# A change to a kernel

A Trainium2 kernel in raw Bass. Each change is traced through the code before it is run; then its result is given, and at the end why.

## The inputs

From the reference program:

~~~python
kernel_name = 'mk_vit_tower_cls_d1_tok_img1024_r4_167cc9'
~~~

The reference program's inputs, by name, type and shape:

~~~text
x: float32 [32, 3, 96, 96]
cls_tok: float32 [1, 1, 256]
L0_tok_W: float32 [768, 256]
L0_tok_b: float32 [256]
L0_tok_cls_token: float32 [1, 1, 256]
L0_tok_pos_emb: float32 [37, 256]
L0_attn_qkv_w: float32 [768, 256]
L0_attn_qkv_b: float32 [768]
L0_attn_o_w: float32 [256, 256]
L0_attn_o_b: float32 [256]
L0_attn_q_norm_w: float32 [16]
L0_attn_q_norm_b: float32 [16]
L0_attn_k_norm_w: float32 [16]
L0_attn_k_norm_b: float32 [16]
L0_ffn_w_gate: int32 [768, 256]
L0_ffn_w_up: int32 [768, 256]
L0_ffn_w_down: int32 [256, 768]
~~~

## The kernel

This version passes the check below. Parts that the changes do not touch are left out, as marked.

~~~python
from contextlib import ExitStack
import concourse.bass as bass
from concourse import mybir
from concourse.alu_op_type import AluOpType as ALU
ACT = mybir.ActivationFunctionType
F32 = mybir.dt.float32
F16 = mybir.dt.float16
I32 = mybir.dt.int32
AX = mybir.AxisListType
P = 128
BANK = 512
IMAGES, CH, SIDE, PATCH = 32, 3, 96, 16
GRID = SIDE // PATCH
EMB = 256
KE = EMB // P
TOK = GRID * GRID + 2
TABLE = TOK + 2
FEAT = CH * PATCH * PATCH
KF = FEAT // P
HALF = PATCH // 2
GI = 3
GT = GI * TOK
NG = -(-IMAGES // GI)
LAST_ROWS = (IMAGES - GI * (NG - 1)) * TOK
XIMG = 16
XROWS = XIMG * GRID
XTILES = IMAGES // XIMG
HEADS, HD = 16, 16
QKV = 3 * EMB
SIDE_HEADS = P // TOK
CH_HEADS = P // HD
BLOCKS = GI * KE * SIDE_HEADS
# ... lines 33 to 37 left out
MT = HID // P
# ... lines 39 to 44 left out
NEWTON_TURNS = 3
FFN_SLOT = 3
NEWTON_OPS = 3 * NEWTON_TURNS + 1
# ... lines 48 to 50 left out
class Group:
    def __init__(self, i, c):
        self.n = 2 * i + c
        self.buf = c % 2
        self.turn = i + c // 2
        self.real = not isinstance(self.n, int) or 0 <= self.n < NG
# ... lines 57 to 60 left out
        self.real = not known or 0 <= self.n < NCH
# ... lines 62 to 66 left out
def vit_kernel(nc, x, cls_tok, w_emb, b_emb, cls_token, pos_emb, qkv_w, qkv_b, o_w, o_b,
               qn_w, qn_b, kn_w, kn_b, w_gate, w_up, w_down, out):
    with ExitStack() as ctx:
# ... lines 70 to 75 left out
        xrow = sb("xrow", [P, XTILES, CH, PATCH, GRID, PATCH])
        xcut = sb("xcut", [P, CH, 2, GRID, HALF * PATCH])
        xpt = sb("xpt", [P, KF, (NG + 1) * GI, TOK])
        xs = sb("xs", [P, 2, KF, GT])
# ... lines 80 to 92 left out
        par = sb("par", [P, SIDE_HEADS ** 2])
        qln = sb("qln", [P, 3, SIDE_HEADS])
        kln = sb("kln", [P, 3, SIDE_HEADS])
# ... lines 96 to 104 left out
        qk = sb("qk", [P, 2, 2 * EMB])
        sq = sb("sq", [P, 2 * EMB])
# ... lines 107 to 112 left out
        qh = sb("qh", [P, KE, GI, SIDE_HEADS, TOK])
        kh = sb("kh", [P, KE * SIDE_HEADS, GT])
# ... lines 115 to 130 left out
        wraw = xrow.rearrange("p t c a w b -> p t (c a w b)")[:, 0].bitcast(I32).rearrange("p (n e) -> p n e", n=3)
        w16 = sb("w16", [P, 3, MT * EMB], F16)
# ... lines 133 to 141 left out
        score_ps = ctx.enter_context(nc.psum_tensor("score_ps", [P, SB, BANK], F32))
        spare_ps = ctx.enter_context(nc.psum_tensor("spare_ps", [P, 2, BANK], F32))
        gu_ps, acc_ps = spare_ps[:, 0], spare_ps[:, 1]
        ptq_ps0, ptq_ps1, out_ps, emb_ps = bank("ptq_ps0"), bank("ptq_ps1"), bank("out_ps"), bank("emb_ps")
        x_banks = [score_ps[:, 0], score_ps[:, 1], spare_ps[:, 0], spare_ps[:, 1]]
        x_loaded = [[sem(f"x_loaded{t}_{c}") for c in range(CH)] for t in range(XTILES)]
        wemb_loaded, wqkv_loaded, wo_loaded = sem("wemb_loaded"), sem("wqkv_loaded"), sem("wo_loaded")
        ffn_loaded = [sem(f"ffn_loaded{i}") for i in range(3)]
# ... lines 150 to 155 left out
        means_done, bmeans_done, qln_ready = sem("means_done"), sem("bmeans_done"), sem("qln_ready")
# ... lines 157 to 159 left out
        xcut_ready = [sem(f"xcut_ready{t}") for t in range(XTILES)]
        xt_done, xt_evac_act, xt_evac_dve = sem("xt_done"), sem("xt_evac_act"), sem("xt_evac_dve")
# ... lines 162 to 167 left out
        h_ready, stats1_done, mv1_done, ve1_done = sem("h_ready"), sem("stats1_done"), sem("mv1_done"), sem("ve1_done")
        rstd1_done, xn1_done = sem("rstd1_done"), sem("xn1_done")
        res_ready, x1t_evac = sem("res_ready"), sem("x1t_evac")
        qk_ready, v_ready, sq_done, ss_done = sem("qk_ready"), sem("v_ready"), sem("sq_done"), sem("ss_done")
        newton_done = sem("newton_done")
        ve_qk_done, rstd_qk_done, qkn_done, qkt_evac = sem("ve_qk_done"), sem("rstd_qk_done"), sem("qkn_done"), sem("qkt_evac")
# ... lines 174 to 177 left out
        rstd2_done, xn2_done, x2hi_done, x2lo_done = sem("rstd2_done"), sem("xn2_done"), sem("x2hi_done"), sem("x2lo_done")
        w16_ready, fwt_done, fwt_evac = sem("w16_ready"), sem("fwt_done"), sem("fwt_evac")
        gu_free, gu_done, tanh_done, gated_done = sem("gu_free"), sem("gu_done"), sem("tanh_done"), sem("gated_done")
        hhi_done, hlo_done, down_done = sem("hhi_done"), sem("hlo_done"), sem("down_done")
        acc_free, y_stored = sem("acc_free"), sem("y_stored")
        out_rows = out.rearrange("b t e -> (b t) e")
        FW_SETS = MT * KE
# ... lines 185 to 190 stand in the diff
        W_BATCHES = (QKV // P) * KE // 4 + KE * KE // 4
        AHEAD = 2
        LOOP_SLOT = FFN_SLOT + 2
        steady = (NG - AHEAD - LOOP_SLOT) // 2
        assert LOOP_SLOT + 2 * steady == NG - AHEAD and NCH * CG == NG + 1
        g0, g1, g2 = (Group(0, n) for n in range(3))
# ... lines 197 to 203 left out
            return tail_tile(c, m) % TAIL_RING if in_tail(c, m) else m % RING
        def gu_bank(c, m):
            return (emb_ps, gu_ps, score_ps[:, 1], ptq_ps0)[tail_tile(c, m) % TAIL_RING] if in_tail(c, m) else gu_ps
        def x2_bank(g):
            return ptq_ps1 if isinstance(g.n, int) and g.n >= g9.n else out_ps
        def acc_bank(c):
# ... lines 210 to 221 stand in the diff
        def xs_turns(g):
            return g.turn - (FIRST_XS + (g.buf - FIRST_XS) % 2) // 2 + 1
        def ffn_batches(w):
            return range(w * FW_SETS // FW_BATCH, (w + 1) * FW_SETS // FW_BATCH)
        def slots(eng, run_slot):
            for s in range(LOOP_SLOT):
                run_slot(0, s)
            with eng.Fori(0, steady) as i:
# ... lines 230 to 239 left out
        def kh_slots(j):
            second = SIDE_HEADS + (j + 1) % SIDE_HEADS
# ... lines 242 to 248 left out
        def x_turned(n):
            return x_bank(n)[:, 0:XT_WP * XROWS].rearrange("p (wp b hp) -> p wp b hp", wp=XT_WP, b=XIMG)
        def x_patches(n):
            t, f, w0 = n // XT_BATCHES, n % XT_BATCHES // (GRID // XT_WP), n % (GRID // XT_WP) * XT_WP
            tokens = xpt[:, f, t * XIMG:(t + 1) * XIMG, 2:TOK]
            return tokens.rearrange("p b (hp wp) -> p wp b hp", wp=GRID)[:, w0:w0 + XT_WP]
        block = ctx.enter_context(nc.Block())
        @block.sync
        def _(sp):
# ... lines 258 to 277 left out
            sp.wait_ge(xcut_ready[0], KF)
            for n, w in enumerate((w_gate, w_up)):
                sp.dma_start(wraw[:, n].rearrange("p (t k) -> p t k", t=MT), w.rearrange("(t p) k -> p t k", p=P)).then_inc(ffn_loaded[n], 16)
            sp.dma_start(wraw[:, 2].rearrange("p (t k) -> p t k", t=KE), w_down.rearrange("(t p) k -> p t k", p=P)).then_inc(ffn_loaded[2], 16)
            def move_v(g):
                if not g.real:
                    return
                count = g.n + 1
                sp.wait_ge(v_ready, count)
                sp.wait_ge(v2_free, count)
                for im in range(GI):
                    for hp in range(2):
                        sp.dma_start(v2[hp * TOK:(hp + 1) * TOK, g.buf, im, hp * HD:(hp + 1) * HD], vt[im * TOK:(im + 1) * TOK, g.buf, hp]).then_inc(v_moved[g.buf], 16)
            def slot(i, s):
                move_v(Group(i, s + 1))
            move_v(g0)
# ... lines 294 to 302 left out
        def _(pool):
# ... lines 304 to 329 left out
            def residual(g):
                if not g.real:
                    return
                pool.wait_ge(h_ready, g.n + 1)
                nc.gpsimd.tensor_tensor(h2[0:GT, g.n], h_emb[0:GT, g.buf], bo[0:GT], ALU.add).then_inc(res_ready, 1)
            def rstd_of_tokens(g):
                if not g.real:
                    return
                pool.wait_ge(ve1_done, g.n + 1)
                nc.gpsimd.tensor_tensor(rstd1[0:GT, g.buf:g.buf + 1], ve1[0:GT, g.buf:g.buf + 1],
                                        mhalf[0:GT], ALU.pow).then_inc(rstd1_done, 1)
# ... lines 341 to 348 left out
                pool.wait_ge(h2_ready, g.n + 1)
                nc.gpsimd.tensor_copy(h2[0:GT, g.n], hcur[0:GT]).then_inc(h2_kept, 1)
            def norm_qk(g):
                if not g.real:
                    return
                pool.wait_ge(rstd_qk_done, g.n + 1)
# ... lines 355 to 360 stand in the diff
                pool.wait_ge(rsum_done, g.n + 1)
                view = prob[0:GT, g.buf]
                nc.gpsimd.tensor_tensor(view, view, rsum[0:GT, g.buf].unsqueeze(2).to_broadcast([GT, BLOCKS, TOK]),
                                        ALU.mult).then_inc(probs_ready, 1)
            def low_hidden(c, m):
                if not c.real:
                    return
                n, T = c.n * MT + m, CG * GT
                pool.wait_ge(hhi_done, n + 1)
# ... lines 370 to 377 stand in the diff
                if first:
                    low_hidden(c, 0)
                    norm_probs(Group(i, s))
                    low_hidden(c, 1)
                    rstd_of_residual(Group(i, s - 1))
                    keep_residual(Group(i, s - 1))
# ... lines 384 to 389 left out
                    keep_residual(Group(i, s - 1))
            for g in (g0, g1):
                rstd_of_tokens(g)
                residual(g)
            for f in range(ACT_CUTS, KF):
                pool.wait_ge(x_loaded[1][f // 2], 16)
# ... lines 396 to 401 stand in the diff
            norm_probs(g9)
            low_hidden(c3, 1)
            rstd_of_residual(g8)
            keep_residual(g8)
            low_hidden(c3, 2)
            low_hidden(c3, 3)
# ... lines 408 to 414 left out
            low_hidden(c4, 1)
            keep_residual(g10)
            for m in range(2, MT):
                low_hidden(c4, m)
            for m in range(c5.tiles):
                low_hidden(c5, m)
# ... lines 421 to 428 stand in the diff
                        pe.wait_ge(xcut_pool_ready, f + 1 - ACT_CUTS)
                    for w0 in range(0, GRID, XT_WP):
                        n = t * XT_BATCHES + f * (GRID // XT_WP) + w0 // XT_WP
                        x_bank_free(pe, n)
                        for w in range(XT_WP):
                            mm = pe.transpose(x_bank(n)[:, w * XROWS:(w + 1) * XROWS], xcut[0:XROWS, f // 2, f % 2, w0 + w],
                                              ident[0:XROWS, 0:XROWS])
                        mm.then_inc(xt_done, 1)
# ... lines 437 to 447 left out
            turn_x(0)
            pe.wait_ge(table_loaded, 16 * 4)
            pe.wait_ge(sel_ready, 1)
            pe.matmul(out_ps[0:GT, 0:EMB], row_sel[:], row_table[:], start=True, stop=True).then_inc(tok_turned, 1)
            pe.wait_ge(wemb_loaded, 32)
            def embed(g):
                if not g.real:
                    return
# ... lines 456 to 466 stand in the diff
                    features = xpt[:, f, g.n * GI:(g.n + 1) * GI].rearrange("p b t -> p (b t)") if embedded_from_xpt(g) else xs[:, g.buf, f]
                    mm = pe.matmul(emb_bank(g)[0:GT, 0:EMB], features, wemb[:, f // 2, f % 2], start=(f == 0), stop=(f == KF - 1))
                mm.then_inc(emb_done, 1)
            def turn_xn1(g):
                if not g.real:
                    return
                pe.wait_ge(xn1_done, g.n + 1)
                if emb_bank(g) is not emb_ps and positive(g.n - 1):
                    pe.wait_ge(qkt_evac, QKT_EVACS * (g.n - 1))
                for k in range(KE):
                    mm = pe.transpose(emb_ps[:, k * GT:(k + 1) * GT], xn1[0:GT, g.buf, k * P:(k + 1) * P], ident[0:GT, 0:GT])
                mm.then_inc(x1t_done, 1)
            def project_qk(g):
# ... lines 480 to 484 left out
                elif g.n == 2:
                    pe.wait_ge(wt_evac, W_BATCHES)
                for k in range(KE):
                    mm = pe.matmul(ptq_ps0[0:GT], x1t[:, g.buf, k], wqkv[:, k, 0:2 * EMB], start=(k == 0), stop=(k == KE - 1))
                mm.then_inc(qk_done, 1)
            def project_v(g):
                if not g.real:
                    return
                for k in range(KE):
                    mm = pe.matmul(ptq_ps1[0:GT, 0:EMB], x1t[:, g.buf, k], wqkv[:, k, 2 * EMB:QKV], start=(k == 0), stop=(k == KE - 1))
                mm.then_inc(v_done, 1)
            def turn_qk(g):
                if not g.real:
                    return
                pe.wait_ge(qkn_done, g.n + 1)
                if g.real and (not isinstance(g.n, int) or g.n + 1 < NG):
                    pe.wait_ge(x1t_evac, g.n + 2)
                for k in range(2 * KE):
                    mm = pe.transpose(emb_ps[:, k * GT:(k + 1) * GT], qk[0:GT, g.buf, k * P:(k + 1) * P], ident[0:GT, 0:GT])
                mm.then_inc(qkt_done, 1)
            def scores(g):
                if not g.real:
                    return
                pe.wait_ge(qkt_evac, QKT_EVACS * (g.n + 1))
                if positive(g.n):
                    pe.wait_ge(sub_done, g.n)
                for a in range(KE):
                    for im in range(GI):
                        bank, at = divmod((im * KE + a) * SIDE_HEADS, BLOCKS // SB)
                        mm = pe.matmul(score_ps[0:GT, bank, at * TOK:(at + SIDE_HEADS) * TOK],
                                       qh[:, a, im].rearrange("p i q -> p (i q)"),
                                       kh[:, a * SIDE_HEADS:(a + 1) * SIDE_HEADS, im * TOK:(im + 1) * TOK], start=True, stop=True)
                mm.then_inc(scores_done, 1)
            def turn_probs(g):
                if not g.real:
                    return
                pe.wait_ge(probs_ready, g.n + 1)
                if not isinstance(g.n, int) or g.n + 2 < NG:
                    pe.wait_ge(qk_ready, g.n + 3)
                    pe.wait_ge(v_ready, g.n + 3)
                for w in range(BLOCKS // 2):
                    im, of_im = divmod(w, SIDE_HEADS)
# ... lines 527 to 530 left out
                    src = prob[0:rows, g.buf, 2 * w:2 * w + 2].rearrange("p b k -> p (b k)")
# ... lines 532 to 534 left out
            def attend(g):
# ... lines 536 to 538 left out
                pe.wait_ge(v_moved[g.buf], 16 * 2 * GI * (g.turn + 1))
# ... lines 540 to 544 left out
                for a in range(KE):
                    for im in range(GI):
                        for c in range(NPAIR // KE):
                            at = im * PT_IM + (a * (NPAIR // KE) + c) * TOK
                            mm = pe.matmul(out_ps[c * 32:(c + 1) * 32, a * GT + im * TOK:a * GT + (im + 1) * TOK],
                                           v2[:, g.buf, im, :, a * (NPAIR // KE) + c],
# ... lines 551 to 569 left out
            def gate_up(c, m):
# ... lines 571 to 578 left out
                elif tail_tile(c, m) < TAIL_RING:
# ... lines 580 to 608 left out
            def slot(i, s):
                c, first = Chunk(i, s), s % 2 == 1
                if s > 0:
                    embed(Group(i, s + 2))
                if first:
                    down(Chunk(i, s - 2), 5)
                if not first:
                    down(c, 1)
                    gate_up(c, 3)
                    down(c, 2)
                if s > FFN_SLOT:
                    turn_xn2(Group(i, s - 2))
                turn_probs(Group(i, s - 1))
                scores(Group(i, s))
                if s <= FFN_SLOT:
                    turn_xn2(Group(i, s - 2))
# ... lines 625 to 631 stand in the diff
                if s <= FFN_SLOT:
                    turn_qk(Group(i, s + 1))
                project_qk(Group(i, s + 2))
                if s > FFN_SLOT:
                    turn_qk(Group(i, s + 1))
                gate_up(c, 1 if first else 5)
                project_v(Group(i, s + 2))
                down(c, 0 if first else 4)
                project_out(Group(i, s - 1))
                if first:
# ... lines 642 to 651 stand in the diff
                        w, n = divmod(b * FW_BATCH + q, FW_SETS)
                        src = w16[:, w, n * P:(n + 1) * P]
                        mm = pe.transpose(spare_ps[:, b % 2].bitcast(F16)[:, q * P:(q + 1) * P], src, ident16[:])
                    mm.then_inc(fwt_done, 1)
            embed(g0)
            pe.wait_ge(tok_added, 1)
            embed(g1)
            turn_xn1(g0)
            pe.wait_ge(wt_evac, 4)
            pe.wait_ge(qkv_w_centred, KE)
            project_qk(g0)
            project_v(g0)
            turn_xn1(g1)
            embed(g2)
            pe.wait_ge(qk_ready, 1)
# ... lines 667 to 678 stand in the diff
            down(c2, 5)
            turn_probs(g8)
            gate_up(c3, 0)
            attend(g8)
            turn_qk(g10)
            gate_up(c3, 1)
            project_out(g8)
# ... lines 686 to 713 left out
            for m in range(c5.tiles):
                down(c4, m + 2)
                gate_up(c5, m)
            down(c4, 5)
            for m in range(c5.tiles):
                down(c5, m)
# ... lines 720 to 726 stand in the diff
                for f in features:
                    act.wait_ge(x_loaded[t][f // 2], 16)
                    act.wait_ge(xt_done, XT_BATCHES * (t - 1) + 2 * (f + 1))
                    nc.scalar.copy(xcut_at(f), half_patches(t, f)).then_inc(xcut_ready[t], 1)
            def load_xs(g):
# ... lines 732 to 739 stand in the diff
            for m in range(4):
                act.wait_ge(wt_done, m + 1)
                src = (ptq_ps0, ptq_ps1)[m % 2]
                if m % 2 == 0:
                    cp = nc.scalar.copy(wqkv[:, m // 2, 0:3 * P], src[:, 0:3 * P])
                else:
                    nc.scalar.copy(wqkv[:, m // 2, 3 * P:4 * P], src[:, 0:P])
# ... lines 747 to 753 stand in the diff
                if positive(g.n):
                    act.wait_ge(v2_free, g.n + 2)
                for b in range(2):
                    act.wait_ge(pt_done, 2 * g.n + b + 1)
                    cols = slice(PT_SPLIT) if b == 0 else slice(PT_SPLIT, GI * PT_IM)
                    nc.scalar.copy(pt[:, cols], (ptq_ps0, ptq_ps1)[b][0:PAIR, 0:(PT_SPLIT, GI * PT_IM - PT_SPLIT)[b]]).then_inc(pt_evac, 1)
            def exponentials(g):
                if not g.real:
                    return
                act.wait_ge(sub_done, g.n + 1)
                view = prob[0:GT, g.buf].rearrange("p b k -> p (b k)")
                nc.scalar.activation(view, view, ACT.Exp, scale=float(HD) ** -0.5).then_inc(exp_done, 1)
# ... lines 766 to 772 left out
            def evac_x1t(g):
                if not g.real:
                    return
                act.wait_ge(x1t_done, g.n + 1)
                nc.scalar.copy(x1t[:, g.buf], emb_ps[:, 0:KE * GT].rearrange("p (k t) -> p k t", k=KE)).then_inc(x1t_evac, 1)
            def evac_kt(g, copies):
                if not g.real:
                    return
                for c in copies:
                    act.wait_ge(qkt_done, g.n + 1)
                    nc.scalar.activation(kh[:, kh_slots(c)], emb_ps[:, KE * GT:2 * KE * GT].rearrange("p (a t) -> p a t", a=KE),
                                         ACT.Identity, bias=kln[:, 2, c:c + 1], scale=kln[:, 1, c:c + 1]).then_inc(qkt_evac, 1)
            def evac_qt(g, copies):
                if not g.real:
                    return
                for c in copies:
                    act.wait_ge(qkt_done, g.n + 1)
                    nc.scalar.activation(qh[:, :, :, c], emb_ps[:, 0:KE * GT].rearrange("p (a i t) -> p a i t", a=KE, i=GI),
                                         ACT.Identity, bias=qln[:, 2, c:c + 1], scale=qln[:, 1, c:c + 1]).then_inc(qkt_evac, 1)
            def squares(g):
                if not g.real:
                    return
                act.wait_ge(qk_ready, g.n + 1)
                if positive(g.n):
                    act.wait_ge(ss_done, g.n)
                nc.scalar.activation(sq[0:GT], qk[0:GT, g.buf], ACT.Square).then_inc(sq_done, 1)
# ... lines 799 to 815 left out
            def slot(i, s):
                c, first = Chunk(i, s), s % 2 == 1
                load_xs(Group(i, s + 3))
                if not first:
                    tanh_gate(c, 3)
                high_x2(Group(i, s - 2))
                evac_pt(Group(i, s - 1))
                if not first:
# ... lines 824 to 835 stand in the diff
                    high_hidden(c, 0 if first else 4)
                    evac_ot(Group(i, s - 1))
                    evac_kt(Group(i, s + 1), range(SIDE_HEADS))
                    tanh_gate(c, 1 if first else 5)
                    evac_qt(Group(i, s + 1), range(SIDE_HEADS))
                squares(Group(i, s + 2))
                high_hidden(c, 1 if first else 5)
                if first:
                    tanh_gate(c, 2)
                    high_hidden(c, 2)
            def evac_ffn_weights(batches):
                last = 3 * FW_SETS // FW_BATCH - 1
                for b in batches:
                    done = {last - 1: acc_free, last: gu_free}.get(b, fwt_evac)
                    act.wait_ge(fwt_done, b + 1)
                    w, n = divmod(b * FW_BATCH, FW_SETS)
                    src = spare_ps[:, b % 2].bitcast(F16)[:, 0:FW_BATCH * P]
                    if w < 2:
                        dst = (wgt, wut)[w].rearrange("p k (m c) -> p m k c", c=P)[:, n // KE:(n + FW_BATCH) // KE]
                        nc.scalar.copy(dst, src.rearrange("p (m k c) -> p m k c", k=KE, c=P)).then_inc(done, 1)
                    else:
                        for q in range(FW_BATCH):
                            k, m = divmod(n + q, MT)
                            cp = nc.scalar.copy(wdt[:, m, k * P:(k + 1) * P], src[:, q * P:(q + 1) * P])
                        cp.then_inc(done, 1)
            cut_x(1, range(ACT_CUTS // 2))
            evac_x1t(g0)
# ... lines 863 to 877 stand in the diff
            tanh_gate(c3, 0)
            evac_ot(g8)
            high_hidden(c3, 0)
            evac_kt(g10, range(SIDE_HEADS - 1))
            tanh_gate(c3, 1)
            exponentials(g9)
            evac_kt(g10, range(SIDE_HEADS - 1, SIDE_HEADS))
            evac_qt(g10, range(SIDE_HEADS))
# ... lines 886 to 892 left out
            exponentials(g10)
# ... lines 894 to 911 left out
        def _(dve):
            dve.wait_ge(ident_ready, 1)
            nc.vector.tensor_copy(ident16[:], ident[:]).then_inc(ident16_ready, 1)
            nc.vector.memset(par[:], 0.0).then_inc(par_ready, 1)
            dve.wait_ge(par_ready, 1)
            nc.vector.tensor_reduce(par[:, 0:CH_HEADS], ident.rearrange("p (r d) -> p r d", d=HD), AX.X, ALU.add).then_inc(par_ready, 1)
            dve.wait_ge(par_ready, 2)
            nc.vector.tensor_reduce(qln[:, 0], par.rearrange("p (i j) -> p i j", j=SIDE_HEADS), AX.X, ALU.add).then_inc(par_ready, 1)
            nc.vector.tensor_reduce(kln[:, 0], par.rearrange("p (i j) -> p j i", j=SIDE_HEADS), AX.X, ALU.add).then_inc(par_ready, 1)
# ... lines 921 to 929 stand in the diff
            for k in range(KE):
                nc.vector.tensor_reduce(wmean[:, k], wqkv[:, k, 0:2 * EMB].rearrange("p (h d) -> p h d", d=HD), AX.X, ALU.add).then_inc(means_done, 1)
            for k in range(KE):
                dve.wait_ge(means_done, KE + k)
                nc.vector.tensor_scalar(wmean[:, k], wmean[:, k], 1.0 / HD, None, ALU.mult).then_inc(means_done, 1)
                dve.wait_ge(means_done, KE + k + 1)
# ... lines 936 to 938 left out
            def centre_bias():
# ... lines 940 to 943 left out
                nc.vector.tensor_scalar(bmean[0:GT], bmean[0:GT], 1.0 / HD, None, ALU.mult).then_inc(bmeans_done, 1)
# ... lines 945 to 951 left out
            def place_ln_params():
                dve.wait_ge(cols_loaded, 16 * 4)
                dve.wait_ge(par_ready, 4)
                for side, ln in enumerate((qln, kln)):
                    for n in range(2):
                        nc.vector.tensor_scalar(ln[:, 1 + n], ln[:, 0], lnp[:, 2 * side + n:2 * side + n + 1], None, ALU.mult).then_inc(qln_ready, 1)
            def shift_scores(g):
# ... lines 959 to 961 left out
                largest = smax[0:GT, g.buf].rearrange("p (j b) -> p j b", j=SB)
                dve.wait_ge(scores_done, g.n + 1)
                nc.vector.tensor_reduce(largest, view, AX.X, ALU.max).then_inc(max_done, 1)
                dve.wait_ge(max_done, g.n + 1)
                if positive(g.n - 1):
                    dve.wait_ge(pt_done, 2 * (g.n - 1))
# ... lines 968 to 973 stand in the diff
                dve.wait_ge(emb_done, g.n + 1)
                if positive(g.n - 1):
                    dve.wait_ge(res_ready, g.n - 1)
                nc.vector.tensor_tensor(h_emb[0:GT, g.buf], emb_bank(g)[0:GT, 0:EMB], tok_add[0:GT], ALU.add).then_inc(h_ready, 1)
                dve.wait_ge(h_ready, g.n + 1)
                nc.vector.bn_stats(stats1[0:GT, g.buf], h_emb[0:GT, g.buf]).then_inc(stats1_done, 1)
            def token_variance(g):
                if not g.real:
                    return
                nc.vector.bn_aggr(mv1[0:GT, g.buf], stats1[0:GT, g.buf]).then_inc(mv1_done, 1)
                dve.wait_ge(mv1_done, g.n + 1)
                nc.vector.tensor_scalar(ve1[0:GT, g.buf:g.buf + 1], mv1[0:GT, g.buf, 1:2], LN_EPS, None, ALU.add).then_inc(ve1_done, 1)
            def sum_probs(g):
# ... lines 987 to 989 left out
                nc.vector.tensor_reduce(ssum[0:GT, g.buf], prob[0:GT, g.buf], AX.X, ALU.add).then_inc(sum_done, 1)
                dve.wait_ge(sum_done, g.n + 1)
                nc.vector.reciprocal(rsum[0:GT, g.buf], ssum[0:GT, g.buf]).then_inc(rsum_done, 1)
            def norm_tokens(g):
                if not g.real:
                    return
                dve.wait_ge(rstd1_done, g.n + 1)
                if positive(g.n - 1):
                    dve.wait_ge(x1t_done, g.n - 1)
                nc.vector.tensor_scalar(xn1[0:GT, g.buf], h_emb[0:GT, g.buf], mv1[0:GT, g.buf, 0:1], rstd1[0:GT, g.buf:g.buf + 1],
                                        ALU.subtract, ALU.mult).then_inc(xn1_done, 1)
# ... lines 1001 to 1010 left out
            def residual_variance(g):
# ... lines 1012 to 1015 left out
                nc.vector.tensor_scalar(ve2[0:GT], mv2[0:GT, 1:2], LN_EPS, XSCALE ** -2, ALU.add, ALU.mult).then_inc(ve2_done, 1)
            def norm_residual(g):
# ... lines 1018 to 1020 left out
                nc.vector.tensor_scalar(xn2[0:GT], hcur[0:GT], mv2[0:GT, 0:1], rstd2[0:GT], ALU.subtract, ALU.mult).then_inc(xn2_done, 1)
            def bias_qk(g):
# ... lines 1023 to 1027 left out
                nc.vector.tensor_tensor(qk[0:GT, g.buf], ptq_ps0[0:GT], bqkv[0:GT, 0:2 * EMB], ALU.add).then_inc(qk_ready, 1)
            def bias_v(g):
# ... lines 1030 to 1032 left out
                if positive(g.turn):
                    dve.wait_ge(v_moved[g.buf], 16 * 2 * GI * g.turn)
                nc.vector.tensor_tensor(vt[0:GT, g.buf].rearrange("p q d c -> p q c d"), ptq_ps1[0:GT, 0:EMB].rearrange("p (c q d) -> p q c d", q=2, d=HD),
                                        bv[0:GT].rearrange("p (c q d) -> p q c d", q=2, d=HD), ALU.add).then_inc(v_ready, 1)
            def sum_squares(g):
                if not g.real:
                    return
                dve.wait_ge(sq_done, g.n + 1)
                nc.vector.tensor_reduce(ss[0:GT, g.buf], sq[0:GT].rearrange("p (h d) -> p h d", d=HD), AX.X, ALU.add).then_inc(ss_done, 1)
            def variance_qk(g):
                if not g.real:
                    return
                dve.wait_ge(ss_done, g.n + 1)
                nc.vector.tensor_scalar(ve_qk[0:GT], ss[0:GT, g.buf], 1.0 / HD, LN_EPS, ALU.mult, ALU.add).then_inc(ve_qk_done, 1)
            def guess_rstd(g):
                if not g.real:
                    return
                y, half = rstd_qk[0:GT, g.buf], newton[0:GT]
# ... lines 1051 to 1055 left out
                nc.vector.tensor_scalar(y.bitcast(I32), half.bitcast(I32), -1.0, RSQRT_MAGIC, ALU.mult, ALU.add).then_inc(newton_done, 1)
            def newton_turn(g, t):
                if not g.real:
                    return
                y, half = rstd_qk[0:GT, g.buf], newton[0:GT]
                count = g.n * NEWTON_OPS + 3 * t + 2
                dve.wait_ge(newton_done, count)
                nc.vector.scalar_tensor_tensor(out=half, in0=y, scalar=-0.5, in1=y, op0=ALU.mult, op1=ALU.mult).then_inc(newton_done, 1)
                dve.wait_ge(newton_done, count + 1)
                nc.vector.tensor_tensor(half, half, ve_qk[0:GT], ALU.mult).then_inc(newton_done, 1)
                dve.wait_ge(newton_done, count + 2)
                nc.vector.scalar_tensor_tensor(out=y, in0=half, scalar=1.5, in1=y, op0=ALU.add, op1=ALU.mult)\
                    .then_inc(newton_done if t < NEWTON_TURNS - 1 else rstd_qk_done, 1)
            def low_x2(g):
                if not g.real:
                    return
                dve.wait_ge(x2hi_done, g.n + 1)
                nc.vector.tensor_tensor(x2lo[:, :, bass.ds(g.n * GT, GT)], x2_bank(g)[:, 0:KE * GT].rearrange("p (k t) -> p k t", k=KE),
                                        x2hi[:, :, bass.ds(g.n * GT, GT)], ALU.subtract).then_inc(x2lo_done, 1)
            def hidden(c, m):
                if not c.real:
                    return
                n, T = c.n * MT + m, CG * GT
                dve.wait_ge(tanh_done, n + 1)
                nc.vector.scalar_tensor_tensor(out=th[:, ring(c, m), 0:T], in0=th[:, ring(c, m), 0:T], scalar=1.0, in1=gu_bank(c, m)[:, 0:T],
                                               op0=ALU.add, op1=ALU.mult).then_inc(gated_done, 1)
                dve.wait_ge(gated_done, n + 1)
                nc.vector.scalar_tensor_tensor(out=hf[:, ring(c, m), 0:T], in0=gu_bank(c, m)[:, T:2 * T], scalar=0.5 * (QUANT / XSCALE) ** 2 * HSCALE,
                                               in1=th[:, ring(c, m), 0:T], op0=ALU.mult, op1=ALU.mult).then_inc(gu_free, 1)
            def add_ffn(c):
                if not c.real:
                    return
                dve.wait_ge(down_done, c.n * MT + c.tiles)
                dve.wait_ge(h2_kept, c.n * CG + c.groups)
                for q in range(c.groups):
                    row = h2[0:GT, c.n * CG + q]
                    y = nc.vector.scalar_tensor_tensor(out=row, in0=acc_bank(c)[0:GT, q * EMB:(q + 1) * EMB], scalar=QUANT / HSCALE,
                                                       in1=row, op0=ALU.mult, op1=ALU.add)
                y.then_inc(acc_free, 1)
# ... lines 1095 to 1114 stand in the diff
                sum_probs(Group(i, s))
                bias_qk(embedded)
                hidden(c, 1 if first else 5)
                bias_v(embedded)
                add_attention(attended)
                if attended.real:
                    dve.wait_ge(stats2_done, attended.n + 1)
                sum_squares(embedded)
                residual_variance(attended)
                if first:
                    hidden(c, 2)
                variance_qk(embedded)
                guess_rstd(embedded)
                norm_residual(attended)
            for g in (g0, g1):
                embed_tokens(g)
                dve.wait_ge(stats1_done, g.n + 1)
                token_variance(g)
                norm_tokens(g)
            centre_bias()
            bias_qk(g0)
            pair_v_bias()
            bias_v(g0)
            sum_squares(g0)
            variance_qk(g0)
            guess_rstd(g0)
            for t in range(NEWTON_TURNS):
# ... lines 1142 to 1154 stand in the diff
            newton_turn(g10, 1)
            newton_turn(g10, 2)
            hidden(c3, 0)
            shift_scores(g9)
            add_ffn(c2)
            hidden(c3, 1)
            sum_probs(g9)
            add_attention(g8)
            dve.wait_ge(stats2_done, g8.n + 1)
            hidden(c3, 2)
# ... lines 1165 to 1167 left out
            hidden(c3, 3)
            low_x2(g8)
            sum_probs(g10)
            hidden(c3, 4)
# ... lines 1172 to 1174 left out
            hidden(c3, 5)
            norm_residual(g9)
            low_x2(g9)
# ... lines 1178 to 1181 left out
            hidden(c4, 0)
            norm_residual(g10)
            hidden(c4, 1)
            hidden(c4, 2)
            low_x2(g10)
            hidden(c4, 3)
            hidden(c4, 4)
            hidden(c4, 5)
            hidden(c5, 0)
            hidden(c5, 1)
            hidden(c5, 2)
# ... lines 1193 to 1211 left out
~~~

## The check

Each version is built for the chip and then run in the instruction-level simulator with its race detector on. The run must end, and the outputs must be finite and agree with the reference within bounds. A version can fail by a data race, a semaphore race, a deadlock, NaN or inf, wrong values, a read of memory that it has not written, or a refusal by the build. The simulator fills memory that was never written with NaN and refuses most reads of bytes that still belong to an earlier tile. The race detector takes semaphore waits and drains, with what follows from them, as order. Queue order serves between TensorE's matmuls and transposes, except in the row-tile case below; on another engine it does not order a compute instruction's write after an earlier compute instruction's read, whatever the distance. It also counts as data races, when nothing orders them, two engines on one PSUM bank and 32-partition quadrant, reads included; two matmuls from different row tiles of one tiling mode into one bank and quadrant; and two Pool instructions in which different Q7 cores both read or both write the same 16 partitions, the cores being counted from each operand's start partition. A wait on an engine's compute instruction covers its earlier compute instructions. Most reads of SBUF or PSUM bytes last written under another tensor's name are refused, padding included.

## Change 1, to the kernel above

~~~diff
--- before.py
+++ after.py
@@ -185,6 +185,7 @@
         FW_BATCH = 4
         QKT_EVACS = 2 * SIDE_HEADS
         PT_SPLIT = PT_IM + GT
+        XCUT_FIRST = 2
         ACT_CUTS = 4
         XT_WP = 3
         XT_BATCHES = KF * (GRID // XT_WP)
@@ -210,12 +211,14 @@
             return score_ps[:, 0] if in_tail(c, 0) and c.n == c5.n else acc_ps
         def x_bank(n):
             return x_banks[n % len(x_banks)]
+        def dve_evacuates(n):
+            return n % 2 == 1 and not XT_BATCHES <= n < XT_BATCHES + 2 * XCUT_FIRST
+        def wait_x_evac(eng, n):
+            count = sum(dve_evacuates(b) == dve_evacuates(n) for b in range(n + 1))
+            eng.wait_ge(xt_evac_dve if dve_evacuates(n) else xt_evac_act, count)
         def x_bank_free(eng, n):
-            used = n - len(x_banks)
-            if used >= XT_BATCHES:
-                eng.wait_ge(xt_evac_act, used + 1 - XT_BATCHES // 2)
-            elif used >= 0:
-                eng.wait_ge(xt_evac_dve if used % 2 else xt_evac_act, used // 2 + 1)
+            if n >= len(x_banks):
+                wait_x_evac(eng, n - len(x_banks))
         FIRST_XS = LOOP_SLOT + AHEAD
         def embedded_from_xpt(g):
             return isinstance(g.n, int) and g.n < FIRST_XS
@@ -355,6 +358,10 @@
                 view = qk[0:GT, g.buf].rearrange("p (h d) -> p h d", d=HD)
                 nc.gpsimd.tensor_tensor(view, view, rstd_qk[0:GT, g.buf].unsqueeze(2).to_broadcast([GT, 2 * HEADS, HD]),
                                         ALU.mult).then_inc(qkn_done, 1)
+            def squares(g):
+                pool.wait_ge(qk_ready, g.n + 1)
+                pool.wait_ge(ss_done, g.n)
+                nc.gpsimd.tensor_tensor(sq[0:GT], qk[0:GT, g.buf], qk[0:GT, g.buf], ALU.mult).then_inc(sq_done, 1)
             def norm_probs(g):
                 if not g.real:
                     return
@@ -370,8 +377,9 @@
                 nc.gpsimd.tensor_tensor(hlo[:, ring(c, m), 0:T], hf[:, ring(c, m), 0:T], hhi[:, ring(c, m), 0:T], ALU.subtract).then_inc(hlo_done, 1)
             def slot(i, s):
                 c, first = Chunk(i, s), s % 2 == 1
-                rstd_of_tokens(Group(i, s + 2))
-                residual(Group(i, s + 2))
+                if s > 0:
+                    rstd_of_tokens(Group(i, s + 2))
+                    residual(Group(i, s + 2))
                 if not first:
                     low_hidden(c, 3)
                 norm_qk(Group(i, s + 1))
@@ -396,6 +404,9 @@
                 pool.wait_ge(xt_done, 2 * (f + 1))
                 nc.gpsimd.tensor_copy(xcut_at(f), half_patches(1, f)).then_inc(xcut_pool_ready, 1)
             norm_qk(g0)
+            squares(g1)
+            rstd_of_tokens(g2)
+            residual(g2)
             slots(pool, slot)
             norm_qk(g10)
             low_hidden(c3, 0)
@@ -421,8 +432,8 @@
         @block.tensor
         def _(pe):
             pe.wait_ge(ident_ready, 1)
-            def turn_x(t):
-                for f in range(KF):
+            def turn_x(t, features=range(KF)):
+                for f in features:
                     if t == 0 or f < ACT_CUTS:
                         pe.wait_ge(xcut_ready[t], f + 1)
                     else:
@@ -456,11 +467,12 @@
                 if not embedded_from_xpt(g):
                     pe.wait_ge(xs_loaded[g.buf], 16 * xs_turns(g))
                 elif g.n == 0:
-                    pe.wait_ge(xt_evac_act, XT_BATCHES // 2)
-                    pe.wait_ge(xt_evac_dve, XT_BATCHES // 2)
+                    wait_x_evac(pe, XT_BATCHES - 2)
+                    wait_x_evac(pe, XT_BATCHES - 1)
                     pe.wait_ge(xpt_zeroed, 1)
                 elif g.n == XIMG // GI:
-                    pe.wait_ge(xt_evac_act, XTILES * XT_BATCHES - XT_BATCHES // 2)
+                    wait_x_evac(pe, XTILES * XT_BATCHES - 2)
+                    wait_x_evac(pe, XTILES * XT_BATCHES - 1)
                 if positive(g.n - 1) and emb_bank(g) is emb_ps:
                     pe.wait_ge(qkt_evac, QKT_EVACS * (g.n - 1))
                 for f in range(KF):
@@ -625,7 +637,8 @@
                 if 0 <= s < 3:
                     turn_ffn_weights(ffn_batches(s))
                 gate_up(c, 0 if first else 4)
-                turn_xn1(Group(i, s + 2))
+                if s > 0:
+                    turn_xn1(Group(i, s + 2))
                 if not first:
                     down(c, 3)
                 attend(Group(i, s - 1))
@@ -642,10 +655,11 @@
                     gate_up(c, 2)
             def turn_ffn_weights(batches):
                 pe.wait_ge(ident16_ready, 1)
-                pe.wait_ge(w16_ready, 3)
+                pe.wait_ge(w16_ready, batches[0] * FW_BATCH // FW_SETS + 1)
                 for b in batches:
                     if b == 0:
-                        pe.wait_ge(xt_evac_act, (XTILES - 1) * XT_BATCHES + XT_BATCHES // 2)
+                        wait_x_evac(pe, XTILES * XT_BATCHES - 2)
+                        wait_x_evac(pe, XTILES * XT_BATCHES - 1)
                     if b >= 2:
                         pe.wait_ge(fwt_evac, b - 1)
                     for q in range(FW_BATCH):
@@ -667,12 +681,14 @@
             pe.wait_ge(v_ready, 1)
             project_qk(g1)
             project_v(g1)
-            turn_x(1)
+            turn_x(1, range(XCUT_FIRST))
+            turn_qk(g0)
+            turn_x(1, range(XCUT_FIRST, KF))
             pe.wait_ge(wo_ordered, KE * PIECES)
             pe.wait_ge(qk_ready, 2)
             pe.wait_ge(v_ready, 2)
             turn_weights(wo_pairs, KE, KE, 4)
-            turn_qk(g0)
+            turn_xn1(g2)
             slots(pe, slot)
             scores(g9)
             turn_xn2(g7)
@@ -720,7 +736,7 @@
         @block.scalar
         def _(act):
             def evac_x(batches):
-                for n in batches:
+                for n in (b for b in batches if not dve_evacuates(b)):
                     act.wait_ge(xt_done, n + 1)
                     nc.scalar.copy(x_patches(n), x_turned(n)).then_inc(xt_evac_act, 1)
             def cut_x(t, features):
@@ -732,8 +748,8 @@
                 if embedded_from_xpt(g):
                     return
                 if isinstance(g.n, int) and g.n == FIRST_XS:
-                    act.wait_ge(xt_evac_act, XTILES * XT_BATCHES - XT_BATCHES // 2)
-                    act.wait_ge(xt_evac_dve, XT_BATCHES // 2)
+                    wait_x_evac(act, XTILES * XT_BATCHES - 2)
+                    wait_x_evac(act, XTILES * XT_BATCHES - 1)
                     act.wait_ge(xpt_zeroed, 1)
                 act.wait_ge(emb_done, g.n - 1)
                 act.dma_start(xs[:, g.buf], xpt.rearrange("p k b t -> p k (b t)")[:, :, bass.ds(g.n * GT, GT)]).then_inc(xs_loaded[g.buf], 16)
@@ -747,7 +763,7 @@
                     for to, of in pair_order(wqkv[:, m // 2, 2 * EMB:QKV], src[:, P:3 * P]):
                         cp = nc.scalar.copy(to, of)
                 cp.then_inc(wt_evac, 1)
-            evac_x(range(0, XT_BATCHES, 2))
+            evac_x(range(XT_BATCHES))
             def evac_pt(g):
                 if not g.real:
                     return
@@ -824,12 +840,13 @@
                     high_hidden(c, 3)
                 if 0 <= s < 3:
                     evac_ffn_weights(ffn_batches(s))
-                evac_x1t(Group(i, s + 2))
+                if s > 0:
+                    evac_x1t(Group(i, s + 2))
                 if s < FFN_SLOT:
                     evac_ot(Group(i, s - 1))
+                    exponentials(Group(i, s))
                     evac_kt(Group(i, s + 1), range(SIDE_HEADS))
                     evac_qt(Group(i, s + 1), range(SIDE_HEADS))
-                    exponentials(Group(i, s))
                 else:
                     tanh_gate(c, 0 if first else 4)
                     exponentials(Group(i, s))
@@ -863,15 +880,15 @@
             evac_x1t(g1)
             squares(g0)
             cut_x(1, range(ACT_CUTS // 2, ACT_CUTS))
-            evac_x(range(XT_BATCHES, XT_BATCHES + XT_BATCHES // 2))
-            squares(g1)
-            evac_x(range(XT_BATCHES + XT_BATCHES // 2, 2 * XT_BATCHES))
+            evac_x(range(XT_BATCHES, XT_BATCHES + 2 * XCUT_FIRST))
+            act.wait_ge(qln_ready, 4)
+            evac_kt(g0, range(SIDE_HEADS))
+            evac_qt(g0, range(SIDE_HEADS))
+            evac_x(range(XT_BATCHES + 2 * XCUT_FIRST, 2 * XT_BATCHES))
             for m in range(4, 6):
                 act.wait_ge(wt_done, m + 1)
                 nc.scalar.copy(wo[:, m - 4], (ptq_ps0, ptq_ps1)[m % 2][:, 0:EMB]).then_inc(wt_evac, 1)
-            act.wait_ge(qln_ready, 4)
-            evac_kt(g0, range(SIDE_HEADS))
-            evac_qt(g0, range(SIDE_HEADS))
+            evac_x1t(g2)
             slots(act, slot)
             high_x2(g7)
             evac_pt(g8)
@@ -921,9 +938,11 @@
             for f in range(KF):
                 dve.wait_ge(x_loaded[0][f // 2], 16)
                 nc.vector.tensor_copy(xcut_at(f), half_patches(0, f)).then_inc(xcut_ready[0], 1)
-            for n in range(1, XT_BATCHES, 2):
-                dve.wait_ge(xt_done, n + 1)
-                nc.vector.tensor_copy(x_patches(n), x_turned(n)).then_inc(xt_evac_dve, 1)
+            def evac_x(batches):
+                for n in (b for b in batches if dve_evacuates(b)):
+                    dve.wait_ge(xt_done, n + 1)
+                    nc.vector.tensor_copy(x_patches(n), x_turned(n)).then_inc(xt_evac_dve, 1)
+            evac_x(range(XT_BATCHES))
             dve.wait_ge(tok_turned, 1)
             nc.vector.tensor_copy(tok_add[0:GT], out_ps[0:GT, 0:EMB]).then_inc(tok_added, 1)
             dve.wait_ge(wt_evac, 4)
@@ -968,6 +987,9 @@
                 nc.vector.tensor_tensor(prob[0:GT, g.buf].rearrange("p (j b) k -> p j b k", j=SB), view,
                                         largest.unsqueeze(3).to_broadcast([GT, SB, BLOCKS // SB, TOK]),
                                         ALU.subtract).then_inc(sub_done, 1)
+            def cast_ffn_weight(w):
+                dve.wait_ge(ffn_loaded[w], 16)
+                nc.vector.tensor_copy(w16[:, w], wraw[:, w]).then_inc(w16_ready, 1)
             def embed_tokens(g):
                 if not g.real:
                     return
@@ -1095,20 +1117,23 @@
             def slot(i, s):
                 embedded, attended = Group(i, s + 2), Group(i, s - 1)
                 c, first = Chunk(i, s), s % 2 == 1
-                embed_tokens(embedded)
-                if first:
-                    low_x2(Group(i, s - 2))
-                if embedded.real:
-                    dve.wait_ge(stats1_done, embedded.n + 1)
-                newton_turn(Group(i, s + 1), 0)
-                token_variance(embedded)
-                newton_turn(Group(i, s + 1), 1)
-                norm_tokens(embedded)
-                if not first:
-                    hidden(c, 3)
-                    low_x2(Group(i, s - 2))
-                newton_turn(Group(i, s + 1), 2)
+                if s > 0:
+                    embed_tokens(embedded)
+                    if first:
+                        low_x2(Group(i, s - 2))
+                    if embedded.real:
+                        dve.wait_ge(stats1_done, embedded.n + 1)
+                    newton_turn(Group(i, s + 1), 0)
+                    token_variance(embedded)
+                    newton_turn(Group(i, s + 1), 1)
+                    norm_tokens(embedded)
+                    if not first:
+                        hidden(c, 3)
+                        low_x2(Group(i, s - 2))
+                    newton_turn(Group(i, s + 1), 2)
                 shift_scores(Group(i, s))
+                if 0 <= s < 2:
+                    cast_ffn_weight(s + 1)
                 if first:
                     add_ffn(Chunk(i, s - 2))
                 hidden(c, 0 if first else 4)
@@ -1142,13 +1167,18 @@
                 newton_turn(g0, t)
             bias_qk(g1)
             bias_v(g1)
+            place_ln_params()
+            embed_tokens(g2)
+            dve.wait_ge(stats1_done, g2.n + 1)
+            token_variance(g2)
+            norm_tokens(g2)
+            evac_x(range(XT_BATCHES, XTILES * XT_BATCHES))
             sum_squares(g1)
             variance_qk(g1)
             guess_rstd(g1)
-            place_ln_params()
-            for w in range(3):
-                dve.wait_ge(ffn_loaded[w], 16)
-                nc.vector.tensor_copy(w16[:, w], wraw[:, w]).then_inc(w16_ready, 1)
+            for t in range(NEWTON_TURNS):
+                newton_turn(g1, t)
+            cast_ffn_weight(0)
             slots(dve, slot)
             newton_turn(g10, 0)
             low_x2(g7)
~~~

### Trace

1. The hunks, in order.
 - Constants: `XCUT_FIRST = 2` is added.
 - Helpers: `dve_evacuates` and `wait_x_evac` are new, and `x_bank_free` uses them (semaphores `xt_evac_act`, `xt_evac_dve`).
 - Pool: a new `squares` (`sq`, `qk`, `sq_done`). Slot 0 loses `rstd_of_tokens` and `residual`, and the prologue gains `squares(g1)`, `rstd_of_tokens(g2)`, `residual(g2)`.
 - TensorE: `turn_x` takes a feature range. The waits of `embed` and `turn_ffn_weights` are rewritten. `turn_xn1` leaves slot 0. `turn_qk(g0)` moves between the two parts of `turn_x(1)`, and `turn_xn1(g2)` ends the prologue.
 - ScalarE: `evac_x` is filtered, and the `load_xs` waits are rewritten. `evac_x1t` leaves slot 0, and `exponentials` moves ahead of `evac_kt`. `evac_kt(g0)` and `evac_qt(g0)` move ahead of most tile-1 evacuations and of the `wo` evacuations; `evac_x1t(g2)` is added.
 - VectorE: `evac_x` is added and run for tile 1 too. `cast_ffn_weight` is split over the prologue and slots 0 and 1. `embed_tokens(g2)` through `norm_tokens(g2)` and the Newton turns of g1 move to the prologue.

2. Numbers. TOK = 38, GT = 114, NG = 11, SIDE_HEADS = 3, QKT_EVACS = 6, KF = 6, XT_BATCHES = 12, slots 0 to 8. `dve_evacuates(n)` is true for odd n outside 12 to 15. ScalarE takes 0, 2, .., 10, then 12 to 15, then 16, 18, 20, 22: 14 in all. VectorE takes 1, 3, .., 11, then 17, 19, 21, 23: 10 in all. Both engines run these in ascending n, so the computed counts fit.

3. Does `x_bank_free` still protect each reuse in `turn_x`? For n = 16 it waits for batch 12, ScalarE count 7. For n = 21 it waits for 17, VectorE count 7. For n = 23 it waits for 19, VectorE count 8. Within `turn_x` each of the four banks is freed before its rewrite. Closed by `wait_x_evac(eng, n - len(x_banks))`.

4. Can the new prologue deadlock? TensorE turns 12 to 15, then `turn_qk(g0)` waits `qkn_done` 1 and `x1t_evac` 2. Pool reaches `norm_qk(g0)` after copies that need `xt_done` 12, which tile 0 gave. ScalarE gave both x1t evacuations and four cuts earlier. ScalarE then evacuates 12 to 15, waits `qln_ready` 4 and evacuates g0's q and k. `place_ln_params` follows `bias_v(g1)`, which needs only `project_v(g1)`, issued before `turn_x(1)`. No cycle is seen.

5. VectorE's `norm_tokens(g2)` waits `rstd1_done` 3. Pool gets there after `squares(g1)` (`qk_ready` 2 from `bias_qk(g1)`, `ss_done` 1 from `sum_squares(g0)`). VectorE then runs `evac_x(range(XT_BATCHES, ...))`, and TensorE's wait for batch 17 is met. This chain closes as well.

6. Is `sq_done` raised by two engines in a mixed order? ScalarE raises it for g0. VectorE waits on it and raises `ss_done` 1, on which Pool waits before writing `sq` and raising `sq_done` to 2. ScalarE's `squares(g2)` waits `ss_done` 2. The operands are SBUF F32 at partition 0, legal for Pool. Closed by `pool.wait_ge(ss_done, g.n)`.

7. The `wo` evacuations now follow `evac_qt(g0)`. Could `project_qk(g2)` overwrite `ptq_ps0` too early? W_BATCHES = 3 + 1 = 4, which does not cover evacuations 5 and 6. In slot 0, though, `turn_qk(g1)` precedes it and waits `x1t_evac` 3, and `evac_x1t(g2)` stands after the `wo` copies on ScalarE. A wait on that instruction covers the earlier ones. Closed.

8. Does moving `evac_kt(g0)` ahead of the tile-1 evacuations remove any other cover? The x banks are `score_ps[:, 0]`, `score_ps[:, 1]`, `spare_ps[:, 0]`, `spare_ps[:, 1]`. The last users are batch 20 in `score_ps[:, 0]` (ScalarE), 21 in `score_ps[:, 1]` (VectorE), and 22 and 23 in `spare_ps`. For `spare_ps`, `turn_ffn_weights` waits on 22 and 23 at b == 0. For `score_ps`, the next writer is `scores(g0)` in slot 0, ahead of `turn_ffn_weights` in the same slot.

9. `scores(g0)` prints all its waits: `pe.wait_ge(qkt_evac, QKT_EVACS * (g.n + 1))`, which is 6, and `if positive(g.n)`, which is skipped for 0. Before the change ScalarE evacuated all of 12 to 23 ahead of `evac_kt(g0)`, so `qkt_evac` 6 covered batches 20 and 21. Now `evac_qt(g0)` raises it to 6 before `evac_x(range(XT_BATCHES + 2 * XCUT_FIRST, 2 * XT_BATCHES))`, the loop that holds batch 20. Batch 21 is on VectorE, which `qkt_evac` does not cover either.

10. Is there another ordering on TensorE between batch 23 and `scores(g0)`? The waits are:
 - `turn_x` n = 22 and 23: evacuations 18 and 19, each before 20 and 21 on its engine.
 - `wo_ordered`: its producer is left out. None appears after those evacuations in the printed ScalarE and VectorE prologues.
 - `qk_ready` 2 and `v_ready` 2: `bias_qk(g1)` and `bias_v(g1)`, ahead of VectorE's `evac_x`.
 - `turn_weights`: its body is left out; it fills the ptq banks.
 - `turn_xn1(g2)`: `xn1_done` 3, raised by `norm_tokens(g2)` ahead of VectorE's tile-1 `evac_x`, and `qkt_evac` 6, as in step 9.
 - Slot 0: `embed` is skipped, and `turn_probs(Group(0, -1))` is not real. The FFN weights have not yet been turned, so chunk work at s = 0 is taken as not real.
None of the printed waits covers batch 20 or 21.

11. Do the bytes meet? Eight banks less two spare and four single ones leave SB = 2, so BLOCKS // SB = 9. `scores` writes banks 0 and 1, columns 0 to 341, partitions 0 to 113. Batches 20 and 21 are read by `x_turned(n)`, `x_bank(n)[:, 0:XT_WP * XROWS]`, columns 0 to 287 on all partitions. The write overlaps the reads in both banks. The Trainium skill (PSUM) states that two engines on one bank and quadrant at once collide, and that the hardware neither arbitrates nor stalls.

12. The rest, briefly. `h_emb` buffer 0, rewritten for g2, is protected by `emb_done` 3, since `embed(g2)` follows `turn_xn1(g1)`, which waits `xn1_done` 2. Newton counts stay at 10 per group, and slot 0 skips g1's turns. `w16_ready` is w + 1 for w = 0, 1, 2, matching casts in the prologue, slot 0 and slot 1. `exponentials` ahead of `evac_kt` needs `sub_done`, which does not depend on the k evacuation of the next group. These close.

13. Weighing. The one fault is the write by `scores(g0)` to both `score_ps` banks with no printed order after ScalarE's read of batch 20 and VectorE's read of batch 21. The former cover was lost when the q/k evacuation of g0 was moved forward. The race detector goes by waits, so timing would not hide it. The only doubt is the unprinted body of `turn_weights` and the unprinted producer of `wo_ordered`. The forecast is a data race on PSUM.

Verdict before the run: it fails with a data race (chance of passing: 12 in 100).

### Result

The version failed with a data race.

~~~text
PsumBankConflict: PSUM bank conflict (core 0): PE WRITE(score_ps) and the earlier Activation READ(score_ps) both use PSUM bank 0, partitions 0-31, and nothing orders them: the earlier instruction is Activation instruction #40 and engine PE is only synchronized with Activation instructions through #39.
Prior Instruction I-1906 : ACT TensorCopy wait:S[xt_done]>=21 out=[dt.float32@xpt_set+6082:[[8208, 128], [1, 3], [38, 16], [6, 6]]] in=[dt.float32@score_ps_set:[[1024, 128], [1, 288]]]  update:S[xt_evac_act]++1
Current Instruction I-637 :  PE Matmult wait:S[qkt_evac]>=6 out=[dt.float32@score_ps_set:[[1024, 114], [1, 114]]] in=[dt.float32@kh_set:[[684, 128], [114, 3], [1, 38]], dt.float32@qh_set:[[684, 128], [1, 114]]] start_tensor_calc=True stop_tensor_calc=True tile_size=(128, 128) tile_position=(0, 0) 
~~~

## Trying a fix

Steps 9 and 10 found it. Activation #40, waiting `xt_done` 21, evacuates batch 20; #39 is batch 18, whose evacuation `turn_x` awaited. `scores(g0)`, waiting `qkt_evac` 6, must also wait for batches 20 and 21, the latter on VectorE in `score_ps` bank 1.

~~~diff
--- before.py
+++ after.py
@@ -521,4 +521,7 @@
                 if positive(g.n):
                     pe.wait_ge(sub_done, g.n)
+                else:
+                    wait_x_evac(pe, XTILES * XT_BATCHES - 4)
+                    wait_x_evac(pe, XTILES * XT_BATCHES - 3)
                 for a in range(KE):
                     for im in range(GI):
~~~

The waits become `xt_evac_act` 13 and `xt_evac_dve` 9, which cover the last reads of both `score_ps` banks before g0 writes them. All transposes feeding those copies precede `slots`, and neither copy needs `scores(g0)`, so no cycle arises. Later groups still wait on `sub_done`. The remaining risk is a second fault in the moved prologue or slot 0, behind left-out lines, that the early stop hid. Chance of passing: 84 in 100.

The patched version passed the check.

The run confirms that waiting for batches 20 and 21 before `scores(g0)` is enough for the check; the patched version was not run on a chip. The patch cures the fault and keeps the whole change. Its price is that all of g0's score matmuls, and the TensorE work queued behind them, wait for both copies: the bank 0 matmuls also wait for batch 21, in bank 1. The two waits were not tested apart, so the run does not prove the VectorE one alone.

## Why change 1 failed

The rule that decides the case is in the check: two engines on one PSUM bank and quadrant need an order, reads included. Before the change every tile-1 batch was evacuated on ScalarE ahead of `evac_qt(g0)`, so the wait on `qkt_evac` protected both banks. After it, batch 20 follows `evac_qt(g0)` on ScalarE and batch 21 is on VectorE, so that wait covers neither.

A chip could be harmed: the PSUM page says that a collision spoils reads, and a write that lands early would replace image data not yet copied to `xpt`. Whether the accesses meet on a chip is not run.

The trace in hindsight. The forecast of the trace was right. Steps 8 and 9 decided it. Recounted: ScalarE takes 14 batches and VectorE 10, and batch 20 is the 13th on ScalarE, batch 21 the 9th on VectorE. Steps 10 and 13 left the body of `turn_weights` and the producer of `wo_ordered` open; the message settles for ScalarE that neither brings the missing order. Step 10 took the chunk work of slot 0 as not real on partial evidence. The VectorE half is not named by the message; it is likely the same fault, and the patched version orders it. The pass also shows that no second fault was hidden behind the first one in this check.

To carry over. When an engine's work is reordered or moved to another engine, list each wait elsewhere that covered earlier instructions of that engine only through its queue position, and check the first user of every shared PSUM bank, the first loop trip included.
